# A change to a kernel

A Trainium2 kernel in raw Bass. Each change is traced through the code before it is run; then its result is given, and at the end why.

## The inputs

From the reference program:

~~~python
kernel_name = 'mk_conv_attn_hybrid_d2_conv_nchw512_59d656'
~~~

The reference program's inputs, by name, type and shape:

~~~text
x: float32 [8, 512, 32, 32]
L0_conv_gn_w: float32 [512]
L0_conv_gn_b: float32 [512]
L0_conv_w_qkv: float32 [1536, 512]
L0_conv_b_qkv: float32 [1536]
L0_conv_w_proj: float32 [512, 512]
L0_conv_b_proj: float32 [512]
L1_attn_W_qkv: float32 [1536, 512]
L1_attn_b_qkv: float32 [1536]
L1_attn_W_out: float32 [512, 512]
L1_attn_b_out: float32 [512]
L1_ffn_qidx: int32 [512, 512]
L1_ffn_scales: float32 [4096]
L1_ffn_W: float32 [512, 512]
~~~

## The kernel

This version passes the check below. Parts that the changes do not touch are left out, as marked.

~~~python
from contextlib import ExitStack
import concourse.bass as bass
import numpy as np
from concourse import mybir
F32 = mybir.dt.float32
F32R = mybir.dt.float32r
I32 = mybir.dt.int32
ALU = mybir.AluOpType
ACT = mybir.ActivationFunctionType
AX_X = mybir.AxisListType.X
P = 128
B, C, L = 8, 512, 1024
CH = C // P
HEADS = 8
HD = C // HEADS
PAIRS = HEADS // 2
HALF = 512
SC = L // P
UNITS = PAIRS * SC
NF4_W = C * C // B // P
GROUPS = 32
GN_EPS = 1e-5
LN_EPS = 1e-5
HI, LO = 0, 1
SPLITS = ((HI, HI), (HI, LO), (LO, HI))
# ... lines 26 to 29 left out
QK_ORDER = [("Q", 0, 0), ("K", 0, 0), ("Q", 0, 1), ("K", 0, 1), ("K", 1, 0), ("Q", 1, 0), ("Q", 1, 1), ("K", 1, 1),
            ("Q", 2, 0), ("K", 2, 0), ("Q", 2, 1), ("K", 2, 1), ("Q", 3, 0), ("K", 3, 0), ("Q", 3, 1), ("K", 3, 1)]
def QK(kind, pair, half, rel=0):
    return ("QK", rel, QK_ORDER.index((kind, pair, half)))
def V(s, rel=0):
    return ("V", rel, s)
def H(j):
    return ("H", -1, j)
WHOLE = (0, 1)
FILL = {
# ... lines 40 to 61 left out
TILES = [t for k in range(UNITS) for t, parts in FILL.get(k, []) if 1 in parts]
FULL_TILES = [t for t in TILES if t[0] != "G"]
NEXT_QKV = [t for t in FULL_TILES if t[1] == 1]
def deferred(k):
    return k % SC < SC - 1 and sum(t[0] != "G" for t, _ in FILL.get(k, [])) == 1 and 1 in FILL[k][0][1]
GN_STATS = {9: 0, 11: 1, 13: 2, 15: 3}
GN_AGGREGATE, GN_POWER, GN_AFFINE = 16, 23, 24
GN_SCALE = {24: (0,), 25: (1,), 26: (2,), 27: (3,)}
GN_LO = {25: (0,), 26: (1,), 27: (2,), 28: (3,)}
def exists(tile, b):
    if not isinstance(b, int):
        return True
    return {-1: tile[1] == 1, 0: tile[1] != -1, B - 1: tile[1] != 1, B: tile[1] == -1}.get(b, True)
def bank_of(tile):
    if tile[0] != "G":
        return FULL_TILES.index(tile) % 2
    (k,) = [k for k in FILL if (tile, WHOLE) in FILL[k]]
    return 1 - bank_of(FILL[k][0][0])
def bank_user_before(tile, b):
    n = TILES.index(tile)
    for m in range(n - 1, n - 2 * len(TILES), -1):
        prev, prev_b = TILES[m % len(TILES)], b + m // len(TILES)
        if bank_of(prev) != bank_of(tile):
            continue
        if isinstance(prev_b, int) and prev_b < -1:
            return None
        if exists(prev, prev_b):
            return prev, prev_b + prev[1]
    return None
assert len(FULL_TILES) % 2 == 0
FFN0, FFN1, NEXT0, NEXT1 = range(4)
BESIDE_LAST_BATCH = {
# ... lines 94 to 100 left out
BESIDE_LAST_PROJECTION = {
# ... lines 102 to 108 left out
def layer0(nc, sem, x, w_qk_t, w_v_t, w_proj_t, b_v, vectors, group_mean, qidx, scales, t_dram, w_lora_dram):
    ctx = ExitStack()
    def sb(name, shape, dt=F32):
        return ctx.enter_context(nc.sbuf_tensor(name, shape, dt))
    with ctx:
# ... lines 114 to 129 left out
        bias = sb("bias", [P, 5, CH])
        BQ, BK, BP, GW, GB = range(5)
# ... lines 132 to 152 left out
        s_ps = [ctx.enter_context(nc.psum_tensor(f"scores{h}", [P, L], F32)) for h in range(2)]
        pv_ps = ctx.enter_context(nc.psum_tensor("pv_ps", [P, L], F32))
        fill_ps = [ctx.enter_context(nc.psum_tensor(f"fill{i}", [P, HALF], F32)) for i in range(2)]
# ... lines 156 to 167 left out
        ready = {k: sem(f"{k}_tile_ready") for k in ("QK", "V", "H", "G")}
        evacuated = {k: sem(f"{k}_tile_evacuated") for k in ("QK", "V", "H", "G")}
# ... lines 170 to 180 left out
        def count(tile, b):
            return per_batch[tile[0]] * b + tile[2] + 1
        def wait(eng, s, value):
            if not isinstance(value, int) or value > 0:
                eng.wait_ge(s, value)
        def chunk(b, i):
            return x0[:, i, :] if isinstance(b, int) and b == 0 else x_ring[:, i % 2, :]
        def body_loop(eng, body):
            body(0)
            with eng.Fori(1, B - 1) as b:
                body(b)
            body(B - 1)
        def sync(sp, loads, late_res):
            def load_stats(b, i):
                if i >= 2:
                    sp.wait_ge(stats_done, CH * b + i - 1)
                elif isinstance(b, int) and b == 1:
                    sp.wait_ge(weights_split, 4)
                elif not isinstance(b, int) or b > 1:
                    sp.wait_ge(t_stored[i], 32 * (b - 1))
                sp.dma_start(x_ring[:, i % 2, :], x[b, i * P:(i + 1) * P, :]).then_inc(stats_loaded[i % 2], 16)
            def load_norm(b, i):
                if i >= 2:
                    sp.wait_ge(xn_done, CH * b + i - 1)
                else:
                    sp.wait_ge(stats_done, CH * b + i + 3)
                sp.dma_start(x_ring[:, i % 2, :], x[b, i * P:(i + 1) * P, :]).then_inc(norm_loaded[i % 2], 16)
            def load_residual(b, i):
                if i >= 2:
                    sp.wait_ge(t_stored[i % 2], 32 * b + 16)
                else:
                    sp.wait_ge(xn_done, CH * (b + 1) + i + 3)
                sp.dma_start(x_ring[:, i % 2, :], x[b, i * P:(i + 1) * P, :]).then_inc(res_loaded[i % 2], 16)
            def store_t(b, o):
                sp.wait_ge(evacuated["H"], 8 * b + 2 * o + 2)
                src = late_res[o] if isinstance(b, int) and b == B - 1 else x_ring[:, o % 2, :]
                sp.dma_start(t_dram[b, o * P:(o + 1) * P, :], src).then_inc(t_stored[o % 2], 16)
            def load_nf4_indices(b):
                if not isinstance(b, int) or b > 0:
                    sp.wait_ge(nf4_done, 32 * b - 2)
                sp.dma_start(nf4_q[:, :], qidx[b]).then_inc(nf4_q_loaded, 16)
            def load_nf4_scales(b):
                sp.dma_start(nf4_scale[:, :], scales[b]).then_inc(nf4_scale_loaded, 16)
            def store_nf4(b):
                sp.wait_ge(nf4_done, 32 * b + 32)
                sp.dma_start(w_lora_dram[b], nf4_w[:, :]).then_inc(nf4_stored, 16)
            def copy_k(b, pair, half):
                sp.wait_ge(evacuated["QK"], count(QK("K", pair, half), b))
                cols = slice(half * HALF, (half + 1) * HALF)
                sp.dma_start(kk[64:128, 0, :, cols].bitcast(F32), kk[0:64, 0, :, cols].bitcast(F32)).then_inc(k_copied[half], 16)
                sp.dma_start(kk[0:64, 1, :, cols].bitcast(F32), kk[64:128, 1, :, cols].bitcast(F32)).then_inc(k_copied[half], 16)
# ... lines 232 to 296 left out
        def tensor(pe, step1):
            def split_product(out, stationary, moving, parts, before_last_chunk=None):
                steps = [(c, a, m) for c in range(CH) for a, m in SPLITS]
                cut = len(steps) // 2
                for part in parts:
                    for k in range(part * cut, (part + 1) * cut):
                        c, a, m = steps[k]
                        if k == len(steps) - len(SPLITS) and before_last_chunk:
                            before_last_chunk()
                        mm = pe.matmul(out, stationary(a, c), moving(m, c), start=(k == 0), stop=(k == len(steps) - 1))
                return mm
# ... lines 308 to 364 left out
            def values(b, k):
                s = k % SC
                pe.wait_ge(vs_ready, UNITS * b + k + 1)
                for half in range(2):
                    if s == 0:
                        wait(pe, a_done, 2 * (PAIRS * b + k // SC) - 1 + half)
                    for h in range(2):
                        mm = pe.matmul(pv_ps[64 * h:64 * h + 64, half * HALF:(half + 1) * HALF],
                                       vs[:, k % 2, h * HD:(h + 1) * HD],
                                       probs[:, k % 2, h, half * HALF:(half + 1) * HALF],
                                       start=(s == 0), stop=(s == SC - 1))
                mm.then_inc(pv_done, 1)
            pe.wait_ge(const_loaded, 16 * 2)
            tile(G1, -1, WHOLE)
# ... lines 379 to 405 left out
        def scalar(act, step1):
            def evacuate(t, b):
# ... lines 408 to 411 left out
                which, pair, half = QK_ORDER[n]
                act.wait_ge(ready["QK"], count(t, bb))
                cols = slice(half * HALF, (half + 1) * HALF)
                ps = fill_ps[bank_of(t)]
                if which == "K":
                    wait(act, scores_ready[1], UNITS * bb + SC * (pair - 1) + 4 * (half + 1))
                    dst = [kk[64 * h:64 * h + 64, h, HI, cols] for h in range(2)]
                    add = [bias[64 * h:64 * h + 64, BK, pair:pair + 1] for h in range(2)]
                else:
                    wait(act, scores_ready[1], UNITS * bb + SC * (pair - 1))
                    dst = [qq[64 * h:64 * h + 64, pair % 2, h, cols] for h in range(2)]
                    add = [bq_scaled[64 * h:64 * h + 64, pair:pair + 1] for h in range(2)]
# ... lines 424 to 426 left out
            def exponentials(b, k):
                g = UNITS * b + k
                for h in range(2):
                    act.wait_ge(max_ready[h], g + 1)
                    wait(act, pv_done, g - 1 if not isinstance(g, int) or g > 1 else 0)
                    nc.scalar.activation(probs[:, k % 2, h, :], s_ps[h][:, :], ACT.Exp,
                                         bias=neg_max[:, k % 2, h:h + 1],
                                         accum_out=row_sum[:, k % 2, h:h + 1]).then_inc(exp_done[h], 1)
            def attention_hi(b, pair):
                act.wait_ge(pv_done, UNITS * b + SC * (pair + 1))
                wait(act, ready["H"], 8 * b)
                for half in range(2):
                    cols = slice(half * HALF, (half + 1) * HALF)
                    nc.scalar.activation(a_sb[:, HI, pair, cols], pv_ps[:, cols], ACT.Copy).then_inc(a_hi_done, 1)
            def normalised_hi(b, i):
                act.wait_ge(x_scaled, CH * b + i + 1)
                wait(act, ready["QK"], 16 * b)
                nc.scalar.activation(xn[:, HI, i, :], chunk(b, i), ACT.Copy).then_inc(xn_hi_done, 1)
            act.wait_ge(qk_loaded, 16)
# ... lines 446 to 481 left out
        def vector(dve, step1, late_res):
            def evacuate(t, b):
# ... lines 484 to 501 left out
                elif kind == "V":
                    dve.wait_ge(ready["V"], count(t, bb))
                    wait(dve, vs_ready, UNITS * bb - SC + n + 1 if not isinstance(bb, int) or bb > 0 else 0)
                    nc.vector.tensor_tensor(v_sb[:, n, :], ps[:, :], bv_rows[:, :], ALU.add)\
                        .then_inc(evacuated["V"], 1)
                elif kind == "H":
                    o, half = n // 2, n % 2
                    dve.wait_ge(ready["H"], count(t, bb))
                    if late:
                        dve.wait_ge(late_loaded[o], 16)
# ... lines 512 to 514 left out
                    nc.vector.scalar_tensor_tensor(out=slot, in0=ps[:, :], scalar=bias[:, BP, o:o + 1], in1=slot,
                                                   op0=ALU.add, op1=ALU.add).then_inc(evacuated["H"], 1)
                elif n == 0:
                    group_spread(bb)
                else:
                    dve.wait_ge(ready["G"], count(t, bb))
                    nc.vector.tensor_scalar(var_eps[:, :], ps[:, 0:CH], GN_EPS, None, ALU.add)\
                        .then_inc(evacuated["G"], 1)
            def statistics(b, i):
                if isinstance(b, int) and b == 0:
                    dve.wait_ge(x0_loaded[i], 16)
                else:
                    dve.wait_ge(stats_loaded[i % 2], 32 * (b - 1) + 16 * (i // 2 + 1))
                for half in range(2):
                    ins = nc.vector.bn_stats(st[:, i, half, :], chunk(b, i)[:, half * HALF:(half + 1) * HALF])
                ins.then_inc(stats_done, 1)
            def aggregate(b):
                dve.wait_ge(stats_done, CH * (b + 1))
                nc.vector.memset(g_tmp[:, :], 0.0)
                for i in range(CH):
                    ins = nc.vector.bn_aggr(mv[:, i, :], st[:, i, :, :])
                ins.then_inc(gn_aggregated, 1)
            def group_spread(b):
                dve.wait_ge(ready["G"], count(G1, b))
                nc.vector.tensor_copy(g_mean[:, :], fill_ps[bank_of(G1)][:, 0:CH]).then_inc(evacuated["G"], 1)
                dve.wait_ge(evacuated["G"], count(G1, b))
                nc.vector.tensor_tensor(dev[:, :], mv[:, :, 0], g_mean[:, :], ALU.subtract).then_inc(gn_chain, 1)
                dve.wait_ge(gn_chain, 2 * b + 1)
                nc.vector.tensor_tensor(dev2[:, :], dev[:, :], dev[:, :], ALU.mult).then_inc(gn_chain, 1)
                dve.wait_ge(gn_chain, 2 * b + 2)
                nc.vector.tensor_tensor(spread[:, :], dev2[:, :], mv[:, :, 1], ALU.add).then_inc(gn_aggregated, 1)
            def affine(b):
                dve.wait_ge(gn_power_out, b + 1)
                nc.vector.tensor_tensor(g_scale[:, :], rstd[:, :], bias[:, GW, :], ALU.mult).then_inc(gn_affine, 1)
                dve.wait_ge(gn_affine, 3 * b + 1)
                nc.vector.tensor_tensor(g_tmp[:, :], g_mean[:, :], g_scale[:, :], ALU.mult).then_inc(gn_affine, 1)
                dve.wait_ge(gn_affine, 3 * b + 2)
                nc.vector.tensor_tensor(g_shift[:, :], bias[:, GB, :], g_tmp[:, :], ALU.subtract).then_inc(gn_affine, 1)
            def scale_x(b, i):
                if not isinstance(b, int) or b > 0:
                    dve.wait_ge(norm_loaded[i % 2], 32 * (b - 1) + 16 * (i // 2 + 1))
                if i == 0:
                    dve.wait_ge(gn_affine, 3 * (b + 1))
                slot = chunk(b, i)
                nc.vector.tensor_scalar(slot, slot, g_scale[:, i:i + 1], g_shift[:, i:i + 1], ALU.mult, ALU.add)\
                    .then_inc(x_scaled, 1)
            def normalised_lo(b, i):
                dve.wait_ge(xn_hi_done, CH * b + i + 1)
                nc.vector.tensor_tensor(xn[:, LO, i, :], chunk(b, i), xn[:, HI, i, :].bitcast(F32),
                                        ALU.subtract).then_inc(xn_done, 1)
            def attention_lo(b, pair):
                for half in range(2):
                    dve.wait_ge(a_hi_done, 2 * (PAIRS * b + pair) + half + 1)
                    cols = slice(half * HALF, (half + 1) * HALF)
                    nc.vector.tensor_tensor(a_sb[:, LO, pair, cols], pv_ps[:, cols], a_sb[:, HI, pair, cols].bitcast(F32),
                                            ALU.subtract).then_inc(a_done, 1)
            def maxima(b, k, h):
                dve.wait_ge(scores_ready[h], UNITS * b + k + 1)
                nc.vector.tensor_reduce(neg_max[:, k % 2, h:h + 1], s_ps[h][:, :], AX_X, ALU.max,
                                        negate=True).then_inc(max_ready[h], 1)
            def inverse_sums(b, k):
                g = UNITS * b + k
                for h in range(2):
                    dve.wait_ge(exp_done[h], g + 1)
                wait(dve, vs_ready, g - 1 if not isinstance(g, int) or g > 1 else 0)
                nc.vector.reciprocal(inv_sum[:, k % 2, :], row_sum[:, k % 2, :]).then_inc(inv_ready, 1)
            nc.vector.memset(neg_half[:, :], -0.5).then_inc(const_made, 1)
            dve.wait_ge(const_loaded, 16 * 2)
            nc.vector.tensor_scalar(bq_scaled[:, :], bias[:, BQ, :], 0.125, None, ALU.mult).then_inc(const_made, 1)
            for i in range(CH):
                statistics(0, i)
# ... lines 586 to 651 left out
        def gpsimd(pool, step1):
            def power(b):
                pool.wait_ge(evacuated["G"], 2 * (b + 1))
                nc.gpsimd.tensor_tensor(rstd[:, :], var_eps[:, :], neg_half[:, :], ALU.pow).then_inc(gn_power_out, 1)
            def dequantise(b, k):
# ... lines 657 to 666 left out
                elif k > 0:
                    nc.gpsimd.tensor_tensor(nf4_w[:, :], nf4_w[:, :], nf4_pick[:, :], ALU.add).then_inc(nf4_done, 1)
            pool.wait_ge(const_made, 1)
            power(0)
            def body(b):
                last = isinstance(b, int) and b == B - 1
                for k in range(UNITS):
# ... lines 674 to 676 left out
                    if pair == 0:
                        pool.wait_ge(evacuated["V"], 8 * b + s + 1)
                    wait(pool, pv_done, g - 1 if not isinstance(g, int) or g > 1 else 0)
                    if k == 1:
                        pool.wait_ge(nf4_q_loaded, 16 * b + 16)
                        wait(pool, nf4_stored, 16 * b)
                    elif k > 1:
                        pool.wait_ge(nf4_done, 32 * b + k)
# ... lines 685 to 700 left out
        engines = {"sync": sync, "tensor": tensor, "scalar": scalar, "vector": vector, "gpsimd": gpsimd}
        spent = {"QK": (ready["QK"], 16 * B), "QK read": (evacuated["QK"], 16 * B), "scores": (scores_ready[1], UNITS * B),
                 "v": (vs_ready, UNITS * B), "H": evacuated["H"], "nf4": (nf4_stored, 16 * B)}
    return engines, spent
STEPS = (
    [("K", 0, 0), ("K", 1, 0), ("MEAN", FFN0), ("K", 2, 0), ("K", 3, 0), ("K", 0, 1), ("K", 1, 1), ("E", 0), ("VAR", FFN0),
     ("K", 2, 1), ("E", 1), ("DIAG", FFN0), ("K", 3, 1), ("E", 2), ("E", 3), ("CAST", FFN0), ("V", 0), ("V", 1),
     ("T", 0), ("SPLIT", FFN0), ("T", 1), ("X", 0), ("V", 2), ("T", 2), ("X", 1), ("MEAN", FFN1), ("Y", 0, 0), ("Y", 1, 0),
     ("V", 3), ("T", 3), ("X", 2), ("Y", 2, 0), ("VAR", FFN1), ("Y", 3, 0), ("DIAG", FFN1), ("V", 4), ("CAST", FFN1),
     ("T", 4), ("X", 3), ("SPLIT", FFN1), ("V", 5), ("T", 5), ("X", 4), ("MEAN", NEXT0),
     ("V", 6), ("T", 6), ("X", 5), ("V", 7), ("T", 7), ("X", 6), ("Y", 0, 1), ("VAR", NEXT0), ("X", 7), ("Y", 1, 1),
     ("DIAG", NEXT0), ("Y", 2, 1), ("CAST", NEXT0), ("G", 0), ("G", 1), ("G", 2), ("G", 3), ("MEAN", NEXT1), ("Y", 3, 1),
     ("OB",), ("A", 0), ("A", 1), ("VAR", NEXT1), ("A", 2), ("DIAG", NEXT1), ("A", 3), ("CAST", NEXT1),
     ("WF", 0), ("WF", 1), ("WF", 2), ("WF", 3)]
    + [("O", o, 0) for o in range(CH)] + [("SPLIT", NEXT0)] + [("O", o, 1) for o in range(CH)] + [("SPLIT", NEXT1)])
SHARED = ("K", "V", "Y", "WF", "G", "OB", "A", "O")
TILES1 = [s for s in STEPS if s[0] in SHARED]
LATER = {"MEAN", "VAR", "DIAG", "CAST", "SPLIT"}
def step_exists(step, b):
    kind = step[0]
    if kind == "WF":
        return isinstance(b, int) and b == 0
    if not isinstance(b, int):
        return True
    ffn = kind == "Y" or (kind in LATER and step[1] in (FFN0, FFN1))
    following = kind in LATER and not ffn
    return {-1: following, 0: not ffn, B - 1: not following, B: ffn}.get(b, True)
_END = STEPS.index(("O", 0, 1))
_FFN = [s for s in STEPS if s[0] == "Y" or s[0] in LATER and s[1] in (FFN0, FFN1)]
LAST_STEPS = ([(s, B - 1) for s in STEPS[:_END]] + [(("O", 0, 1), B - 1), (("O", 1, 1), B - 1), (("MEAN", FFN0), B)]
              + [(("O", 2, 1), B - 1), (("O", 3, 1), B - 1)]
              + [(s, B) for s in (("VAR", FFN0), ("DIAG", FFN0), ("CAST", FFN0), ("SPLIT", FFN0), ("MEAN", FFN1))]
              + [(("Y", o, 0), B) for o in range(3)]
              + [(s, B) for s in (("VAR", FFN1), ("DIAG", FFN1), ("CAST", FFN1), ("Y", 3, 0), ("SPLIT", FFN1))]
              + [(("Y", o, 1), B) for o in range(CH)])
assert sorted(s for s, b in LAST_STEPS if b == B) == sorted(_FFN)
def bank1_user_before(step, b):
    n = TILES1.index(step)
    for m in range(n - 3, n - 3 * len(TILES1), -1):
        if (m % len(TILES1)) % 3 != n % 3:
            continue
        prev, prev_b = TILES1[m % len(TILES1)], b + m // len(TILES1)
        if isinstance(prev_b, int) and prev_b < 0:
            return None
        if step_exists(prev, prev_b):
            return prev, prev_b
    return None
def layer1(nc, sem, spent, t_dram, w_kv_t, w_q, w_out_t, w_ffn_t, w_lora_dram, b_v, vectors, consts, out):
    ctx = ExitStack()
    def sb(name, shape, dt=F32):
        return ctx.enter_context(nc.sbuf_tensor(name, shape, dt))
    with ctx:
        used = [0]
        def part(name, shape, dt=F32):
            used[0] += -(-int(np.prod(shape[1:])) * 4 // 32) * 32
            return sb(name, shape, dt)
        ke = part("ke", [P, CH, L])
        g_sb = ke[:, 0:2, :].rearrange("p a (b n) -> p (a b) n", b=2)
# ... lines 759 to 764 left out
        MEAN_OF, ONES, IDENT = range(3)
        bias = part("bias1", [P, 3, CH])
        BQ, BK, BO = range(3)
# ... lines 768 to 773 left out
        ob = part("ob", [P, CH])
# ... lines 775 to 783 left out
        wf = part("wf", [P, 2, CH, C], F32R)
        a_hi = part("a_hi", [P, CH, C], F32R)
        sq = part("sq", [P, CH, HALF])
        resid = part("resid", [P, 2, HALF])
        ctx_sb = part("ctx_sb", [P, PAIRS, P])
        late_res = [w[:, 2 * i:2 * i + 2, :].rearrange("p a n -> p (a n)") for w in (wo, wq) for i in range(2)]
        matrix = {"A": {HI: a_hi, LO: a_lo}, "WF": {HI: wf[:, HI, :, :], LO: wf[:, LO, :, :]}}
        tile_ps = [ctx.enter_context(nc.psum_tensor(f"tile{i}", [P, HALF], F32)) for i in range(3)]
        kt_ps = [ctx.enter_context(nc.psum_tensor(f"kt_ps{i}", [P, HALF], F32)) for i in range(2)]
        ctx_ps = ctx.enter_context(nc.psum_tensor("ctx_ps", [P, PAIRS, P], F32))
        cast_ps = ctx.enter_context(nc.psum_tensor("cast_ps", [P, HALF], F32))
        var_ps = ctx.enter_context(nc.psum_tensor("var_ps", [P, HALF], F32))
        names = SHARED + ("T", "X")
        ready = {k: sem(f"l1_{k}_ready") for k in names}
        evacuated = {k: sem(f"l1_{k}_evacuated") for k in names}
        per = {"K": 8, "V": 8, "Y": 8, "WF": 4, "G": 4, "OB": 1, "A": 4, "O": 8, "T": 8, "X": 8}
        const_loaded, kv_loaded, kv_hi, kv_split = sem("l1_const_loaded"), sem("kv_loaded"), sem("kv_hi"), sem("kv_split")
        const_made, ctx_cleared = sem("l1_const_made"), sem("ctx_cleared")
        projections_loaded, ffn_loaded = sem("projections_loaded"), sem("ffn_loaded")
        xc_loaded = [sem(f"xc_loaded{h}") for h in range(2)]
        resid_loaded = [sem(f"resid_loaded{h}") for h in range(2)]
        stored = [sem(f"out_stored{h}") for h in range(2)]
        pool_chain, late_chain, total_ready = sem("pool_chain"), sem("late_chain"), sem("total_ready")
        mean_ready, centred, squared, sq_total_ready = sem("mean_ready"), sem("centred"), sem("squared"), sem("sq_total_ready")
        var_ready, eps_added, rstd_ready = sem("var_ready"), sem("eps_added"), sem("rstd_ready")
        diag_ready, cast_ready, normalised = sem("diag_ready"), sem("cast_ready"), sem("normalised")
        hi_done = {n: sem(f"norm{n}_hi_done") for n in (1, 2)}
        lo_done = {n: sem(f"norm{n}_lo_done") for n in (1, 2)}
        matrix_hi_done = {"A": sem("a_mat_hi_done"), "WF": sem("wf_hi_done")}
        k_max_ready, k_exp_done, k_inv_ready, ctx_done = sem("k_max_ready"), sem("k_exp_done"), sem("k_inv_ready"), sem("ctx_done")
        def number(step):
            kind = step[0]
            if kind in ("K", "Y", "O"):
                return CH * step[2] + step[1]
            return 0 if kind == "OB" else step[1]
        def count(step, b):
            return per[step[0]] * (b - 1 if step[0] == "Y" else b) + number(step) + 1
        def job_index(b, job):
            return 4 * b + job - {-1: -2, B: 2}.get(b, 0) if isinstance(b, int) else 4 * b + job
        def norm_of(b, job):
            return (2, b - 1, job) if job in (FFN0, FFN1) else (1, b + 1, job - 2)
        def halves(t, half):
            return t[:, :, half * HALF:(half + 1) * HALF]
        def wait(eng, s, value):
            if not isinstance(value, int) or value > 0:
                eng.wait_ge(s, value)
        def iterations(eng, step):
            def iteration(b):
                for s in STEPS:
                    if step_exists(s, b):
                        step(s, b)
            iteration(0)
            with eng.Fori(1, B - 1) as b:
                iteration(b)
            for s, b in LAST_STEPS:
                if step_exists(s, b):
                    step(s, b)
        def sync(sp):
            def load_t(b, half):
                if not isinstance(b, int) or b > 1:
                    sp.wait_ge(lo_done[2], 2 * (b - 2) + half + 1)
                elif b == 1:
                    sp.wait_ge(lo_done[1], half + 1)
                sp.dma_start(halves(xc, half), t_dram[b].rearrange("(c p) l -> p c l", p=P)[:, :, half * HALF:(half + 1) * HALF])\
                    .then_inc(xc_loaded[half], 16)
            def step(s, b):
# ... lines 850 to 854 left out
                if kind == "O":
                    n = number(s)
                    wait(sp, evacuated["O"], 8 * b + n - 1)
                    sp.dma_start(resid[:, n % 2, :], t_dram[b, s[1] * P:(s[1] + 1) * P, s[2] * HALF:(s[2] + 1) * HALF])\
                        .then_inc(resid_loaded[n % 2], 16)
# ... lines 860 to 863 left out
            def loads(what):
                if what == "wv spent":
                    sp.dma_start(ke[:, :, :], w_kv_t.rearrange("(c p) n -> p c n", p=P)).then_inc(kv_loaded, 16)
                else:
                    load_t(0, 0)
                    sp.dma_start(cst[:, :, :], consts).then_inc(const_loaded, 16)
                    sp.dma_start(bias[:, :, :], vectors).then_inc(const_loaded, 16)
                    sp.dma_start(bv_rows[:, :], b_v.partition_broadcast(P)).then_inc(const_loaded, 16)
                    load_t(0, 1)
            def rest():
                sp.dma_start(wo[:, :, :], w_out_t.rearrange("(c p) n -> p c n", p=P)).then_inc(projections_loaded, 16)
                sp.dma_start(wq[:, :, :], w_q.rearrange("(c p) n -> p c n", p=P)).then_inc(projections_loaded, 16)
                load_t(1, 0)
                load_t(1, 1)
                sp.dma_start(w_lora, w_lora_dram.rearrange("(c d) (r h) n -> (d r) c (h n)", d=2, h=2)).then_inc(ffn_loaded, 16)
                sp.dma_start(w_raw, w_ffn_t.rearrange("(c p) n -> p c n", p=P)).then_inc(ffn_loaded, 16)
                iterations(sp, step)
                for h in range(2):
                    sp.wait_ge(stored[h], 16 * B)
# ... lines 883 to 885 left out
        def tensor(pe):
            def split_product(out_ap, stationary, moving, before_chunk=None):
                for c in range(CH):
                    if before_chunk:
                        before_chunk(c)
                    for n, (a, m) in enumerate(SPLITS):
                        mm = pe.matmul(out_ap, stationary(a, c), moving(m, c), start=(c == 0 and n == 0),
                                       stop=(c == CH - 1 and n == len(SPLITS) - 1))
                return mm
            def shared_tile(s, b):
# ... lines 896 to 901 left out
                else:
                    wait(pe, evacuated[before[0][0]], count(*before))
                if kind == "K":
                    d, half = s[1], s[2]
# ... lines 906 to 913 left out
                    mm = split_product(ps[:, :], lambda a, c: wf[:, a, c, s[1] * P:(s[1] + 1) * P],
                                       lambda m, c: tn2[:, m, c, :])
                elif kind == "WF":
                    pe.wait_ge(ffn_loaded, 32)
                    for m in range(CH):
                        mm = pe.matmul(ps[:, :], w_lora[:, m, s[1] * P:(s[1] + 1) * P], w_raw[:, m, :],
                                       start=(m == 0), stop=(m == CH - 1))
                elif kind == "G":
                    pe.wait_ge(ctx_done, b + 1)
                    if isinstance(b, int) and b == 0 and s[1] == 0:
                        pe.wait_ge(projections_loaded, 32)
                    mm = pe.matmul(ps[:, :], ctx_sb[:, s[1], :], wo[:, s[1], :], start=True, stop=True)
                elif kind == "OB":
                    pe.wait_ge(evacuated["G"], 4 * b + 4)
                    for o in range(CH):
                        for d in range(CH):
                            mm = pe.matmul(ps[:, o:o + 1], g_sb[:, d, o * P:(o + 1) * P], bias[:, BQ, d:d + 1],
                                           start=(d == 0), stop=(d == CH - 1))
                elif kind == "A":
                    pe.wait_ge(evacuated["G"], 4 * b + 4)
                    for d in range(CH):
                        mm = pe.matmul(ps[:, :], wq[:, d, s[1] * P:(s[1] + 1) * P], g_sb[:, d, :],
                                       start=(d == 0), stop=(d == CH - 1))
                else:
                    mm = split_product(ps[:, :], lambda a, c: matrix["A"][a][:, c, s[1] * P:(s[1] + 1) * P],
                                       lambda m, c: tn1[:, m, c, s[2] * HALF:(s[2] + 1) * HALF],
                                       (lambda c: pe.wait_ge(evacuated["A"], 4 * b + c + 1)) if number(s) == 0 else None)
                mm.then_inc(ready[kind], 1)
            def step(s, b):
                kind = s[0]
                if kind in SHARED:
                    shared_tile(s, b)
                elif kind == "T":
                    n = s[1]
                    if n == 0:
                        pe.wait_ge(k_exp_done, CH * b + CH)
                        if isinstance(b, int) and b == 0:
                            pe.wait_ge(spent["H"], 8 * B)
                    wait(pe, evacuated["T"], 8 * b + n - 1)
                    for d in range(CH):
                        mm = pe.transpose(kt_ps[n % 2][:, d * P:(d + 1) * P], ke[:, d, n * P:(n + 1) * P], cst[:, IDENT, :])
                    mm.then_inc(ready["T"], 1)
                elif kind == "X":
                    n = s[1]
                    pe.wait_ge(evacuated["V"], 8 * b + n + 1)
                    pe.wait_ge(evacuated["T"], 8 * b + n + 1)
                    if n == 0:
                        wait(pe, ctx_done, b)
                    for p in range(PAIRS):
                        for h in range(2):
                            rows, cols = slice(64 * h, 64 * h + 64), slice(p * P + 64 * h, p * P + 64 * h + 64)
                            mm = pe.matmul(ctx_ps[rows, p, rows], v_sb[:, n % 2, cols], kt_sb[:, n % 2, cols],
                                           start=(n == 0 and p == 0), stop=(n == 7), skip_group_check=True)
                    mm.then_inc(ready["X"], 1)
                elif kind == "MEAN":
                    j = job_index(b, s[1])
                    pe.wait_ge(total_ready, j + 1)
                    if isinstance(j, int) and j == 0:
                        pe.wait_ge(const_loaded, 16 * 3)
                        pe.wait_ge(*spent["QK read"])
                    wait(pe, normalised, j)
                    pe.matmul(cast_ps[:, :], cst[:, MEAN_OF, :], total[:, :], start=True, stop=True).then_inc(mean_ready, 1)
                elif kind == "VAR":
                    j = job_index(b, s[1])
                    pe.wait_ge(sq_total_ready, j + 1)
                    wait(pe, eps_added, j)
                    for n in range(4):
                        mm = pe.matmul(var_ps[:, n:n + 1], total[:, n * P:(n + 1) * P], cst[:, MEAN_OF, 0:1],
                                       start=True, stop=True)
                    mm.then_inc(var_ready, 1)
                elif kind == "CAST":
                    j = job_index(b, s[1])
# ... lines 986 to 988 left out
            def rest():
                pe.wait_ge(kv_split, CH)
                iterations(pe, step)
            return step, rest
        def scalar(act):
            def step(s, b):
# ... lines 995 to 1001 left out
                elif kind == "K":
                    d, half = s[1], s[2]
                    act.wait_ge(ready["K"], count(s, b))
                    wait(act, ready["A"], 4 * b)
                    nc.scalar.activation(ke[:, d, half * HALF:(half + 1) * HALF], ps[:, :], ACT.Identity,
                                         bias=bias[:, BK, d:d + 1]).then_inc(evacuated["K"], 1)
                elif kind == "E":
                    d = s[1]
# ... lines 1010 to 1012 left out
                elif kind == "T":
                    act.wait_ge(ready["T"], count(s, b))
                    wait(act, ready["X"], 8 * b + s[1] - 1)
                    nc.scalar.activation(kt_sb[:, s[1] % 2, :], kt_ps[s[1] % 2][:, :], ACT.Copy).then_inc(evacuated["T"], 1)
                elif kind == "G":
                    act.wait_ge(ready["G"], count(s, b))
                    act.wait_ge(k_inv_ready, b + 1)
                    nc.scalar.activation(g_sb[:, s[1], :], ps[:, :], ACT.Copy, scale=k_inv[:, s[1]:s[1] + 1])\
                        .then_inc(evacuated["G"], 1)
                elif kind in ("A", "WF"):
                    act.wait_ge(ready[kind], count(s, b))
                    if kind == "A":
                        wait(act, ready["O"], 8 * b)
                    nc.scalar.activation(matrix[kind][HI][:, s[1], :], ps[:, :], ACT.Copy).then_inc(matrix_hi_done[kind], 1)
                elif kind == "MEAN":
                    j = job_index(b, s[1])
                    n, bb, half = norm_of(b, s[1])
                    act.wait_ge(centred, j + 1)
                    wait(act, sq_total_ready, j)
                    nc.scalar.activation(sq[:, :, :], halves(xc, half), ACT.Square).then_inc(squared, 1)
                elif kind == "SPLIT":
                    n, bb, half = norm_of(b, s[1])
                    act.wait_ge(normalised, job_index(b, s[1]) + 1)
                    if n == 1:
                        if isinstance(bb, int) and bb == 0 and half == 0:
                            act.wait_ge(*spent["scores"])
                        wait(act, ready["O"], 8 * (bb - 1) + 4 * (half + 1) if not isinstance(bb, int) or bb > 0 else 0)
                        dst = halves(tn1[:, HI, :, :], half)
                    else:
                        if half == 1:
                            act.wait_ge(ready["Y"], 8 * bb + 4)
                        dst = tn2[:, HI, :, :]
                    nc.scalar.activation(dst, halves(xc, half), ACT.Copy).then_inc(hi_done[n], 1)
            def rest():
                iterations(act, step)
            return step, rest
        def vector(dve):
            def late_sum(src, chained, last_sem):
                for c in range(1, CH):
                    if c > 1:
                        dve.wait_ge(late_chain, chained + c - 1)
                    ins = nc.vector.tensor_tensor(total[:, :], src[:, 0, :] if c == 1 else total[:, :], src[:, c, :], ALU.add)
                    ins.then_inc(late_chain if c < CH - 1 else last_sem, 1)
            def step(s, b):
# ... lines 1057 to 1070 left out
                elif kind == "V":
                    n = s[1]
                    dve.wait_ge(ready["V"], count(s, b))
                    wait(dve, ready["X"], 8 * b + n - 1)
                    nc.vector.tensor_tensor(v_sb[:, n % 2, :], ps[:, :], bv_rows[:, :], ALU.add).then_inc(evacuated["V"], 1)
                elif kind == "X" and s[1] == 7:
                    dve.wait_ge(k_exp_done, CH * (b + 1))
                    nc.vector.reciprocal(k_inv[:, :], k_sum[:, :]).then_inc(k_inv_ready, 1)
                    dve.wait_ge(ready["X"], 8 * (b + 1))
                    for h in range(2):
                        rows = slice(64 * h, 64 * h + 64)
                        ins = nc.vector.tensor_copy(ctx_sb[rows, :, rows], ctx_ps[rows, :, rows])
                    ins.then_inc(ctx_done, 1)
                elif kind == "OB":
                    dve.wait_ge(ready["OB"], count(s, b))
                    nc.vector.tensor_tensor(ob[:, :], ps[:, 0:CH], bias[:, BO, :], ALU.add).then_inc(evacuated["OB"], 1)
                elif kind in ("A", "WF"):
                    dve.wait_ge(matrix_hi_done[kind], count(s, b))
                    hi, lo = matrix[kind][HI], matrix[kind][LO]
                    nc.vector.tensor_tensor(lo[:, s[1], :], ps[:, :], hi[:, s[1], :].bitcast(F32), ALU.subtract)\
                        .then_inc(evacuated[kind], 1)
                elif kind == "O":
                    o, half, n = s[1], s[2], number(s)
                    dve.wait_ge(ready["O"], count(s, b))
                    dve.wait_ge(evacuated["OB"], b + 1)
                    dve.wait_ge(resid_loaded[n % 2], 16 * (4 * b + n // 2 + 1))
                    if o == 0:
                        wait(dve, stored[half], 16 * b)
                    nc.vector.scalar_tensor_tensor(out=t2[:, o, half * HALF:(half + 1) * HALF], in0=ps[:, :],
                                                   scalar=ob[:, o:o + 1], in1=resid[:, n % 2, :],
                                                   op0=ALU.add, op1=ALU.add).then_inc(evacuated["O"], 1)
                elif kind == "Y":
                    o, half = s[1], s[2]
                    dve.wait_ge(ready["Y"], count(s, b))
                    dst = t2[:, o, half * HALF:(half + 1) * HALF]
                    nc.vector.tensor_tensor(dst, ps[:, :], dst, ALU.add).then_inc(evacuated["Y"], 1)
                elif kind == "MEAN":
                    j = job_index(b, s[1])
# ... lines 1109 to 1116 left out
                elif kind == "VAR":
                    j = job_index(b, s[1])
                    dve.wait_ge(var_ready, j + 1)
                    nc.vector.tensor_scalar(var_eps[:, :], var_ps[:, 0:4], LN_EPS, None, ALU.add).then_inc(eps_added, 1)
                elif kind == "DIAG":
                    j = job_index(b, s[1])
                    dve.wait_ge(rstd_ready, j + 1)
                    wait(dve, cast_ready, j)
                    nc.vector.tensor_tensor(diag[:, :, :], cst[:, IDENT, :].unsqueeze(1).to_broadcast([P, 4, P]),
                                            rstd[:, :].unsqueeze(2).to_broadcast([P, 4, P]), ALU.mult).then_inc(diag_ready, 1)
# ... lines 1127 to 1143 left out
            def rest():
                dve.wait_ge(*spent["nf4"])
                nc.vector.memset(ctx_sb[:, :, :], 0.0).then_inc(ctx_cleared, 1)
                iterations(dve, step)
            return step, rest
        def gpsimd(pool):
            def norm_sum(b, job, part):
# ... lines 1151 to 1157 left out
                if part == 0:
                    if n == 2:
                        pool.wait_ge(evacuated["O"], 8 * bb + 4 * (half + 1))
                    else:
                        pool.wait_ge(xc_loaded[half], 16 * (bb + 1))
                    wait(pool, var_ready, j)
                elif part == 3:
                    pool.wait_ge(squared, j + 1)
# ... lines 1166 to 1174 left out
            def step(s, b):
                if s[0] == "INIT":
                    pool.wait_ge(const_made, 1)
                elif s[0] == "SUM":
                    norm_sum(b, s[1], s[2])
                elif s[0] == "MEAN" and not (isinstance(b, int) and b < 0):
                    for part in range(7) if not (isinstance(b, int) and b == B) else (0, 1, 2, 6):
                        norm_sum(b, s[1], part)
            def rest():
                iterations(pool, step)
            return step, rest
    return {"sync": sync, "tensor": tensor, "scalar": scalar, "vector": vector, "gpsimd": gpsimd}, late_res
def program(nc, x, w_qk_t, w_v_t, w_proj_t, b_v0, vectors0, group_mean,
            w_kv_t, w_q, w_out_t, w_ffn_t, qidx, scales, b_v1, vectors1, consts, t_dram, w_lora_dram, out):
    with ExitStack() as ctx:
        def sem(name):
            return ctx.enter_context(nc.semaphore(name))
# ... lines 1192 to 1195 left out
        def _(sp):
            loads1, rest1 = second["sync"](sp)
            first["sync"](sp, loads1, late_res)
            rest1()
        @block.tensor
        def _(pe):
            step1, rest1 = second["tensor"](pe)
            first["tensor"](pe, step1)
            rest1()
        @block.scalar
        def _(act):
            step1, rest1 = second["scalar"](act)
            first["scalar"](act, step1)
            rest1()
        @block.vector
        def _(dve):
            step1, rest1 = second["vector"](dve)
            first["vector"](dve, step1, late_res)
            rest1()
        @block.gpsimd
        def _(pool):
            step1, rest1 = second["gpsimd"](pool)
            first["gpsimd"](pool, step1)
            rest1()
def kernel(**inputs):
    import concourse.bacc as bacc
    from concourse.bass_utils import run_bass_kernel_spmd
    def columns(*vs):
        return np.ascontiguousarray(np.stack([v.reshape(CH, P).T for v in vs], axis=1))
# ... lines 1225 to 1252 left out
    args = [nc.dram_tensor(k, v.shape, mybir.dt.from_np(v.dtype), kind="ExternalInput").ap() for k, v in arrays.items()]
    args.append(nc.dram_tensor("t_between", (B, C, L), F32).ap())
    args.append(nc.dram_tensor("w_lora", (B, P, NF4_W), F32).ap())
    args.append(nc.dram_tensor("out_0", (B, C, L), F32, kind="ExternalOutput").ap())
# ... lines 1257 to 1260 left out
~~~

## The check

Each version is built for the chip and then run in the instruction-level simulator with its race detector on. The run must end, and the outputs must be finite and agree with the reference within bounds. A version can fail by a data race, a semaphore race, a deadlock, NaN or inf, wrong values, a read of memory that it has not written, or a refusal by the build. The simulator fills memory that was never written with NaN and refuses most reads of bytes that still belong to an earlier tile.

## Change 1, to the kernel above

~~~diff
--- before.py
+++ after.py
@@ -710,10 +710,11 @@
      ("T", 4), ("X", 3), ("SPLIT", FFN1), ("V", 5), ("T", 5), ("X", 4), ("MEAN", NEXT0),
      ("V", 6), ("T", 6), ("X", 5), ("V", 7), ("T", 7), ("X", 6), ("Y", 0, 1), ("VAR", NEXT0), ("X", 7), ("Y", 1, 1),
      ("DIAG", NEXT0), ("Y", 2, 1), ("CAST", NEXT0), ("G", 0), ("G", 1), ("G", 2), ("G", 3), ("MEAN", NEXT1), ("Y", 3, 1),
-     ("OB",), ("A", 0), ("A", 1), ("VAR", NEXT1), ("A", 2), ("DIAG", NEXT1), ("A", 3), ("CAST", NEXT1),
+     ("OB", 0), ("A", 0), ("OB", 1), ("A", 1), ("VAR", NEXT1), ("A", 2), ("OB", 2), ("DIAG", NEXT1), ("A", 3),
+     ("CAST", NEXT1), ("OB", 3),
      ("WF", 0), ("WF", 1), ("WF", 2), ("WF", 3)]
     + [("O", o, 0) for o in range(CH)] + [("SPLIT", NEXT0)] + [("O", o, 1) for o in range(CH)] + [("SPLIT", NEXT1)])
-SHARED = ("K", "V", "Y", "WF", "G", "OB", "A", "O")
+SHARED = ("K", "V", "Y", "WF", "G", "A", "O")
 TILES1 = [s for s in STEPS if s[0] in SHARED]
 LATER = {"MEAN", "VAR", "DIAG", "CAST", "SPLIT"}
 def step_exists(step, b):
@@ -793,10 +794,10 @@
         ctx_ps = ctx.enter_context(nc.psum_tensor("ctx_ps", [P, PAIRS, P], F32))
         cast_ps = ctx.enter_context(nc.psum_tensor("cast_ps", [P, HALF], F32))
         var_ps = ctx.enter_context(nc.psum_tensor("var_ps", [P, HALF], F32))
-        names = SHARED + ("T", "X")
+        names = SHARED + ("T", "X", "OB")
         ready = {k: sem(f"l1_{k}_ready") for k in names}
         evacuated = {k: sem(f"l1_{k}_evacuated") for k in names}
-        per = {"K": 8, "V": 8, "Y": 8, "WF": 4, "G": 4, "OB": 1, "A": 4, "O": 8, "T": 8, "X": 8}
+        per = {"K": 8, "V": 8, "Y": 8, "WF": 4, "G": 4, "OB": 4, "A": 4, "O": 8, "T": 8, "X": 8}
         const_loaded, kv_loaded, kv_hi, kv_split = sem("l1_const_loaded"), sem("kv_loaded"), sem("kv_hi"), sem("kv_split")
         const_made, ctx_cleared = sem("l1_const_made"), sem("ctx_cleared")
         projections_loaded, ffn_loaded = sem("projections_loaded"), sem("ffn_loaded")
@@ -815,7 +816,7 @@
             kind = step[0]
             if kind in ("K", "Y", "O"):
                 return CH * step[2] + step[1]
-            return 0 if kind == "OB" else step[1]
+            return step[1]
         def count(step, b):
             return per[step[0]] * (b - 1 if step[0] == "Y" else b) + number(step) + 1
         def job_index(b, job):
@@ -923,12 +924,6 @@
                     if isinstance(b, int) and b == 0 and s[1] == 0:
                         pe.wait_ge(projections_loaded, 32)
                     mm = pe.matmul(ps[:, :], ctx_sb[:, s[1], :], wo[:, s[1], :], start=True, stop=True)
-                elif kind == "OB":
-                    pe.wait_ge(evacuated["G"], 4 * b + 4)
-                    for o in range(CH):
-                        for d in range(CH):
-                            mm = pe.matmul(ps[:, o:o + 1], g_sb[:, d, o * P:(o + 1) * P], bias[:, BQ, d:d + 1],
-                                           start=(d == 0), stop=(d == CH - 1))
                 elif kind == "A":
                     pe.wait_ge(evacuated["G"], 4 * b + 4)
                     for d in range(CH):
@@ -953,12 +948,20 @@
                     for d in range(CH):
                         mm = pe.transpose(kt_ps[n % 2][:, d * P:(d + 1) * P], ke[:, d, n * P:(n + 1) * P], cst[:, IDENT, :])
                     mm.then_inc(ready["T"], 1)
+                elif kind == "OB":
+                    o = s[1]
+                    if o == 0:
+                        pe.wait_ge(evacuated["G"], 4 * b + 4)
+                    for d in range(CH):
+                        mm = pe.matmul(ctx_ps[:, 0, o:o + 1], g_sb[:, d, o * P:(o + 1) * P], bias[:, BQ, d:d + 1],
+                                       start=(d == 0), stop=(d == CH - 1))
+                    mm.then_inc(ready["OB"], 1)
                 elif kind == "X":
                     n = s[1]
                     pe.wait_ge(evacuated["V"], 8 * b + n + 1)
                     pe.wait_ge(evacuated["T"], 8 * b + n + 1)
                     if n == 0:
-                        wait(pe, ctx_done, b)
+                        wait(pe, evacuated["OB"], b)
                     for p in range(PAIRS):
                         for h in range(2):
                             rows, cols = slice(64 * h, 64 * h + 64), slice(p * P + 64 * h, p * P + 64 * h + 64)
@@ -1081,9 +1084,9 @@
                         rows = slice(64 * h, 64 * h + 64)
                         ins = nc.vector.tensor_copy(ctx_sb[rows, :, rows], ctx_ps[rows, :, rows])
                     ins.then_inc(ctx_done, 1)
-                elif kind == "OB":
+                elif kind == "OB" and s[1] == CH - 1:
                     dve.wait_ge(ready["OB"], count(s, b))
-                    nc.vector.tensor_tensor(ob[:, :], ps[:, 0:CH], bias[:, BO, :], ALU.add).then_inc(evacuated["OB"], 1)
+                    nc.vector.tensor_tensor(ob[:, :], ctx_ps[:, 0, 0:CH], bias[:, BO, :], ALU.add).then_inc(evacuated["OB"], 1)
                 elif kind in ("A", "WF"):
                     dve.wait_ge(matrix_hi_done[kind], count(s, b))
                     hi, lo = matrix[kind][HI], matrix[kind][LO]
~~~

### Trace

1. The diff, hunk by hunk.
 - `STEPS`: the single `("OB",)` becomes `("OB", 0)` to `("OB", 3)`, spread among A and CAST. `SHARED` loses "OB", so `TILES1` shrinks.
 - `names`, `per`: the "OB" semaphores stay, and `per["OB"]` goes from 1 to 4.
 - `number`: OB now returns `step[1]`.
 - tensor `shared_tile`: the OB branch is removed, with its wait on `evacuated["G"]`.
 - tensor `step`: an OB branch writes `ctx_ps[:, 0, o:o + 1]`. X at n == 0 waits on `evacuated["OB"]` instead of `ctx_done`.
 - vector: OB runs only at `s[1] == CH - 1` and reads `ctx_ps[:, 0, 0:CH]`.

2. OB counts. PE increments `ready["OB"]` four times a batch. DVE waits for `count(("OB",3), b)` = 4b+4, which is 4 for b=0, 16 for b=3 and 32 for b=7. `evacuated["OB"]` still gains one per batch, so the O step's `wait_ge(evacuated["OB"], b + 1)` still fits. X(0) of batch b waits for b evacuations: none for b=0, 3 for b=3, 7 for b=7.

3. Can OB write `ctx_ps` while DVE still copies it to `ctx_sb`? On PE the G steps precede OB and execute `pe.wait_ge(ctx_done, b + 1)`, an increment attached to the second copy. DVE is a FIFO and the last copy carries the increment; the first reads other rows, before it. OB therefore comes after the copies. X(0) of batch b+1 waits for the OB evacuation, which lies later still, so the dropped `ctx_done` wait is covered.

4. Do the accumulate bits survive? The Trainium skill's PSUM page states that a first matmul clears the bits of its whole bank over the quadrants written. `ctx_ps` is 4 x 128 x 4 = 2048 bytes, one bank. Each OB column finishes its group of four before the next column starts, and the X group has ended. X(0) of the next batch starts at p == 0 for both h, which clears all four quadrants, so stale OB columns are overwritten. The shape [P,1] and the fp32 operands are those of the removed branch.

5. Does OB(3), now after A(3), lose `g_sb` to the next K evacuation? `g_sb` is a view of `ke[:, 0:2, :]`, and ACT's K evacuation waits `ready["A"]` at 4b, which no longer covers OB(3). It also waits `ready["K"]` of the new batch. That matmul follows OB(3) on PE, and the skill's TensorE page says matmuls complete in program order. That second wait covers the read.

6. What does shrinking `TILES1` do to bank rotation? The old count is K 8, V 8, Y 8, WF 4, G 4, OB 1, A 4, O 8 = 45, a multiple of 3. The new count is 44. In order: K 0–7, V0–V2 8–10, Y(0,0) 11, Y(1,0) 12, V3 13, Y(2,0) 14, Y(3,0) 15, V4–V7 16–19, Y(0..2,1) 20–22, G 23–26, Y(3,1) 27, A 28–31, WF 32–35, O 36–43. `bank1_user_before` compares `(m % len(TILES1)) % 3` with `n % 3`, so a tile's bank is its index modulo 3. The line choosing `ps` is left out, but this function shows the rule.

7. The search runs `range(n - 3, n - 3 * len(TILES1), -1)`. Starting at n-3 skips n-1 and n-2. Is that harmless across the wrap? With 45 it is, since the bank pattern repeats at the seam. With 44, by hand:
 - n=0, K(0,0), bank 0: m=-1 is index 43, bank 1; m=-2 is index 42, bank 0, a match, but skipped. From m=-3: 41 is bank 2, 40 is bank 1, 39 is bank 0. It returns O(3,0) of batch b-1.
 - n=1, K(1,0), bank 1: m=-1 is index 43, bank 1, skipped. From m=-2: 42 and 41 do not match, 40 does. It returns O(0,1).
 - n=2, K(2,0), bank 2: m=-3 gives 41, O(1,1), which is right.
 For n of 3 or more the nearest same-bank tile is n-3, found where it exists; a missing WF or Y leads the search further back.

8. So which reads are unguarded? K(0,0) of batch b waits `evacuated["O"]` at 8(b-1)+4, while bank 0's last tile O(2,1) evacuates at 8(b-1)+7. K(1,0) waits for 8(b-1)+5, while bank 1's O(3,1) evacuates at 8(b-1)+8. For b=1 the waits are 4 and 5 where 7 and 8 are needed; for b=4, 28 and 29 against 31 and 32; for b=7, 52 and 53 against 55 and 56. Batch 0 has no predecessor and is clean.

9. Does another edge order K(0,0) or K(1,0) after those DVE reads? On PE the preceding steps are O(2,1), O(3,1) and SPLIT, none of which waits for their evacuations. O(3,1) itself waits for tile 40. K's own operand waits are left out. Its half-0 operand is produced by SPLIT(NEXT0), placed in `STEPS` before O(0,1), so a wait for that half precedes the O half-1 reads. SPLIT(NEXT1), after O(3,1), concerns half 1. MEAN(FFN0) comes after K(1,0). No printed line closes the gap.

10. Concretely, DVE's `scalar_tensor_tensor` on `in0=ps[:, :]` for O(3,1) begins when `ready["O"]` reaches its last count, and also needs `resid_loaded`. PE meanwhile runs K(0,0) and then K(1,0) into that very bank with `start`, without hearing from DVE. That is a PE write against a DVE read in one bank, and the skill's PSUM page treats such same-bank access as a collision. Even where timing keeps them apart, nothing orders the two accesses.

11. Other places. No printed `assert` tests `len(TILES1) % 3`, so the build is not stopped there. In `LAST_STEPS` Y(0,0) of b=B, index 11, bank 2, reaches m=-3, O(1,1), which is right; Y(1,0), index 12, reaches index 42 through m=-2, also right. The waits all name increments issued earlier in order, so no cycle appears. Values may also change if PE overtakes DVE, but the missing order is met first.

12. Weighing: the `ctx_ps` reuse is sound. The fault is the 44-tile rotation, which leaves the first two K tiles of every batch after the first unordered with the last O evacuations. The forecast is a data race on the tile banks, with an unseen K wait the only thing that could cover it.

Verdict before the run: it fails with a data race (chance of passing: 6 in 100).

### Result

The version failed with a data race.

~~~text
PsumBankConflict: PSUM bank conflict (core 0): DVE READ(tile0) and the earlier PE WRITE(tile0) both use PSUM bank 0, partitions 0-31, and nothing orders them: the earlier instruction is PE instruction #6627 and engine DVE is only synchronized with PE instructions through #6608.
Prior Instruction I-4100 :  PE Matmult out=[dt.float32@tile0_set:[[512, 128], [1, 512]]] in=[dt.float32r@tn1_set+2048:[[8192, 128], [1, 512]], dt.float32r@wkv_set+2048:[[8192, 128], [1, 128]]] start_tensor_calc=False stop_tensor_calc=False tile_size=(128, 128) tile_position=(0, 0) 
Current Instruction I-8532 : DVE TensorScalarPtr wait:S[resid_loaded0]>=64 out=[dt.float32@t2_set+2560:[[4096, 128], [1, 512]]] in=[dt.float32@tile0_set:[[512, 128], [1, 512]], dt.float32@ob_set+2:[[4, 128], [1, 1]], dt.float32@resid_set:[[1024, 128], [1, 512]]] op0=AluOpType.add reverse0=False op1=AluOpType.add reverse1=False apply_transpose=False is_tensor_scalar_addr=False is_scalar_tensor_tensor=True is_tensor_tensor_scan=False negate_second_output=False  update:S[l1_O_evacuated]++1
~~~

## Trying a fix

Steps 7 and 8 found this. The DVE read of `tile0` waiting for `resid_loaded0` at 64 is O(2,1) of batch 0. The PE write from `tn1` and `wkv`, #6627, is K(0,0) of batch 1. The search must also test n-1 and n-2.

~~~diff
--- before.py
+++ after.py
@@ -738,5 +738,5 @@
 def bank1_user_before(step, b):
     n = TILES1.index(step)
-    for m in range(n - 3, n - 3 * len(TILES1), -1):
+    for m in range(n - 1, n - 3 * len(TILES1), -1):
         if (m % len(TILES1)) % 3 != n % 3:
             continue
~~~

K(0,0) now finds tile 42, O(2,1), and K(1,0) finds tile 43, O(3,1), so batch 1 waits for 7 and 8 evacuations. Inside a batch the bank test still gives n-3. DVE can reach both evacuations without a later PE step, so no cycle is expected. The moved OB counts and the `ctx_ps` order hold on recount. The left-out choice of `ps`, likely the index modulo 3, is the remaining risk. Chance of passing: 92 in 100.

The patched version passed the check.

The pass bears out the diagnosis. The patch cures the fault by raising the two waits to the evacuations that the search had skipped; it was not run on a chip. It keeps change 1 whole: K(0,0) now waits for the evacuation of O(2,1), and K(1,0) for that of O(3,1). "must also test n-1 and n-2" says too much: n-1 is never in the same bank, so n-2 alone was missing. `ps` by index modulo 3 was a guess at left-out lines.

## Why change 1 failed

The rule is from the skill's PSUM page: two engines in one bank and quadrant need an ordering. The original 45 tiles protected the shortened search, since a multiple of 3 keeps the nearest tile of the same bank exactly three back, across the wrap too. A run on a chip could go wrong: K's `start` can overwrite a sum that DVE has not read, and the page reports wrong data from colliding accesses.

The trace in hindsight. Steps 6 to 9 decided it: the 44 tiles, the skipped indices and the wait counts recount correctly. Step 4 errs in a side point, "so stale OB columns are overwritten": X writes only `ctx_ps[rows, p, rows]`, so on partitions 64 to 127 the OB columns 0 to 3 stay, harmlessly, since the copy to `ctx_sb` reads the same diagonal blocks. Step 10 errs where "runs K(0,0) and then K(1,0) into that very bank" follows O(3,1): O(3,1) sits in bank 1, which of the two only K(1,0) enters; K(0,0) is in bank 0. The reported pair is O(2,1) against K(0,0), which step 8 had listed. The K(1,0) pair was not run to a report; the patched version has neither gap. Step 9 left open K's operand waits, which are left out; the result shows that none covers K(0,0). Step 6 took the choice of `ps` from `bank1_user_before`, and the message's tile agrees.

To carry over. When a change adds or removes an entry in a cyclic list whose index modulo the number of banks picks a PSUM bank, check that the length is still a multiple of that number, or that the search for the previous user starts right behind the tile, by hand for the first tiles after the wrap.
